# Rework of the start-up phase: bias handling in the conditioning MLP, placement of the first layer, and the split of set-up work among the engines

A Trainium2 kernel in raw Bass, reviewed for correctness before it was run.

## The reference

~~~python
import numpy as np
import jax
import jax.numpy as jnp
def _softmax(x, axis=-1):
    return jax.nn.softmax(x, axis=axis)
def _gelu(x):
    return jax.nn.gelu(x, approximate=True)
def _silu(x):
    return jax.nn.silu(x)
def _sigmoid(x):
    return jax.nn.sigmoid(x)
def _layernorm(x, axis=-1, eps=1e-05):
    m = jnp.mean(x, axis=axis, keepdims=True)
    v = jnp.var(x, axis=axis, keepdims=True)
    return (x - m) / jnp.sqrt(v + eps)
def _scatter_add(tgt, idx, src, axis=0):
    return tgt.at[idx].add(src)
def _segment_sum(src, seg, n):
    return jax.ops.segment_sum(src, seg, n)
kernel_name = 'mk_cond_resid_d2_seqx_r2_8d22db'
def setup_inputs(seed: int=0):
    np.random.seed(seed)
    _w = jnp.asarray
    def _rec_inputs():
        import jax
        import jax.numpy as jnp
        _rk = jax.random.key(seed)
        x = -0.000125 + 0.9999 * jax.random.normal(jax.random.fold_in(_rk, 1), (64, 128, 2048), jnp.float32)
        _lenS = 128 - jax.random.randint(jax.random.fold_in(_rk, 7), (64,), 0, max(1, 128 // 4) + 1, jnp.int32)
        _lenS2 = 128 - jax.random.randint(jax.random.fold_in(_rk, 8), (64,), 0, max(1, 128 // 4) + 1, jnp.int32)
        cond_128 = 0.0061147 + 1.02565 * jax.random.normal(jax.random.fold_in(_rk, 11), (64, 128), jnp.float32)
        fside_S_0 = -0.022604 + 0.987366 * jax.random.normal(jax.random.fold_in(_rk, 12), (128,), jnp.float32)
        return (x, cond_128, fside_S_0)
    x, cond_128, fside_S_0 = _rec_inputs()
    def _L0_cond_setup():
        import jax, jax.numpy as jnp
        import numpy as np
        from jax import lax
        N, C_IN, L = (32, 128, 2048)
        C_OUT, K, GROUPS = (128, 9, 4)
        C_DIM, PAD, STRIDE = (128, 4, 1)
        key = jax.random.key(seed)
        k1, k2, k3, k4, k5 = jax.random.split(key, 5)
        x = jax.random.normal(k1, (N, C_IN, L), dtype=jnp.float32)
        c = jax.random.normal(k2, (N, C_DIM), dtype=jnp.float32)
        weight = jax.random.normal(k3, (C_OUT, C_IN // GROUPS, K), dtype=jnp.float32)
        c_weight = jax.random.normal(k4, (C_OUT, C_DIM), dtype=jnp.float32)
        bias = jax.random.normal(k5, (C_OUT,), dtype=jnp.float32)
        return {'x': x, 'c': c, 'weight': weight, 'c_weight': c_weight, 'bias': bias}
    _L0_cond_all = _L0_cond_setup()
    _L0_cond_in = {k: v for k, v in _L0_cond_all.items() if k in ('weight', 'c_weight')}
    del _L0_cond_all
    def _L1_cond_setup():
        import jax, jax.numpy as jnp
        import numpy as np
        K = 8
        T = 1.0
        D_EMBD = 128
        IN_C = 128
        OUT_C = 128
        BS = 32
        H = 2048
        HID = 128
        key = jax.random.key(seed)
        ks = jax.random.split(key, 10)
        s = lambda fan_in: 1.0 / np.sqrt(fan_in)
        return {'x': jax.random.normal(ks[0], (BS, IN_C, H), dtype=jnp.float32), 'embedding': jax.random.normal(ks[1], (BS, D_EMBD), dtype=jnp.float32), 'W0': jax.random.normal(ks[2], (D_EMBD, HID), dtype=jnp.float32) * s(D_EMBD), 'b0': jnp.zeros((HID,), dtype=jnp.float32), 'W1': jax.random.normal(ks[3], (HID, HID), dtype=jnp.float32) * s(HID), 'b1': jnp.zeros((HID,), dtype=jnp.float32), 'W2': jax.random.normal(ks[4], (HID, K), dtype=jnp.float32) * s(HID), 'b2': jnp.zeros((K,), dtype=jnp.float32), 'weight': jax.random.normal(ks[5], (K, OUT_C, IN_C, 1), dtype=jnp.float32) * s(IN_C), 'bias_k': jax.random.normal(ks[6], (K, OUT_C), dtype=jnp.float32) * 0.1}
    _L1_cond_all = _L1_cond_setup()
    _L1_cond_in = {k: v for k, v in _L1_cond_all.items() if k in ('W0', 'b0', 'W1', 'b1', 'W2', 'b2', 'weight', 'bias_k')}
    del _L1_cond_all
    return {'x': x, 'cond_128': cond_128, 'fside_S_0': fside_S_0, 'L0_cond_weight': _L0_cond_in['weight'], 'L0_cond_c_weight': _L0_cond_in['c_weight'], 'L1_cond_W0': _L1_cond_in['W0'], 'L1_cond_b0': _L1_cond_in['b0'], 'L1_cond_W1': _L1_cond_in['W1'], 'L1_cond_b1': _L1_cond_in['b1'], 'L1_cond_W2': _L1_cond_in['W2'], 'L1_cond_b2': _L1_cond_in['b2'], 'L1_cond_weight': _L1_cond_in['weight'], 'L1_cond_bias_k': _L1_cond_in['bias_k']}
def reference(x, cond_128, fside_S_0, L0_cond_weight, L0_cond_c_weight, L1_cond_W0, L1_cond_b0, L1_cond_W1, L1_cond_b1, L1_cond_W2, L1_cond_b2, L1_cond_weight, L1_cond_bias_k):
    import jax
    import jax.numpy as jnp
    def _L0_cond_ref(x, c, weight, c_weight, bias):
        import jax, jax.numpy as jnp
        import numpy as np
        from jax import lax
        N, C_IN, L = (32, 128, 2048)
        C_OUT, K, GROUPS = (128, 9, 4)
        C_DIM, PAD, STRIDE = (128, 4, 1)
        out = lax.conv_general_dilated(x, weight, window_strides=(STRIDE,), padding=[(PAD, PAD)], dimension_numbers=('NCH', 'OIH', 'NCH'), feature_group_count=GROUPS)
        ctx = jnp.einsum('nd,od->no', c, c_weight)
        out = out + ctx[:, :, None] + bias[None, :, None]
        return out
    def _L1_cond_ref(x, embedding, W0, b0, W1, b1, W2, b2, weight, bias_k):
        import jax, jax.numpy as jnp
        import numpy as np
        K = 8
        T = 1.0
        D_EMBD = 128
        IN_C = 128
        OUT_C = 128
        BS = 32
        H = 2048
        HID = 128
        h = jax.nn.gelu(embedding @ W0 + b0, approximate=False)
        h = jax.nn.gelu(h @ W1 + b1, approximate=False)
        att = jax.nn.softmax((h @ W2 + b2) / T, axis=-1)
        agg_w = jnp.einsum('bk,koi->boi', att, weight[..., 0])
        agg_b = att @ bias_k
        out = jnp.einsum('boi,bih->boh', agg_w, x) + agg_b[:, :, None]
        return out
    x = x + _L0_cond_ref(x, cond_128, L0_cond_weight, L0_cond_c_weight, fside_S_0)
    x = x + _L1_cond_ref(x, cond_128, L1_cond_W0, L1_cond_b0, L1_cond_W1, L1_cond_b1, L1_cond_W2, L1_cond_b2, L1_cond_weight, L1_cond_bias_k)
    return x
_drawn_inputs = setup_inputs
def setup_inputs(seed=0):
    import zlib
    import numpy as np
    out = dict(_drawn_inputs(seed))
    spreads = {'L1_cond_b0': (0.0, 0.627), 'L1_cond_b1': (0.0, 0.436), 'L1_cond_b2': (0.0, 0.348)}
    factors = {'L1_cond_bias_k': 33.446}
    for name, (base, spread) in spreads.items():
        noise = np.random.default_rng([zlib.crc32(name.encode()), seed]).standard_normal(out[name].shape)
        drawn = base * np.exp(spread * noise) if base else spread * noise
        out[name] = jnp.asarray(drawn.astype(out[name].dtype))
    for name, factor in factors.items():
        out[name] = (out[name] * factor).astype(out[name].dtype)
    return out
~~~

## The kernel before

This version passed the check below.

~~~python
from contextlib import ExitStack
import concourse.bass as bass
from concourse import mybir
F32 = mybir.dt.float32
F32R = mybir.dt.float32r
ALU = mybir.AluOpType
ACT = mybir.ActivationFunctionType
AX = mybir.AxisListType
P = 128
PH = 4
U = 4
Q = 32
DMA = 16
AHEAD = 4
LAG = 2
MIX_LATE = 2
OFFSETS = (0, 4, 8, 1, 5, 9, 2, 6, 10, 3, 7, 11)
def after(sample, lag):
    n, k = sample
    return n + (k + lag) // U, (k + lag) % U
def number(sample):
    n, k = sample
    return n * U + k
def done(sample, each=1, lag=0):
    n, k = sample
    return n * (U * each) + (k + 1 + lag) * each
def buf(sample):
    return sample[1] % 2
def uses(sample):
    n, k = sample
    return n * (U // 2) + k // 2
def at_least(eng, sem, value):
    if isinstance(value, int) and value <= 0:
        return
    eng.wait_ge(sem, value)
def cond_resid_kernel(nc, x, cond, bias, conv_w, ctx_w, w0, b0, w1, b1, w2, b2, mix_w, mix_b, out):
    NS, C, T = x.shape
    CG, K = conv_w.shape[1:]
    G = C // CG
    NK = mix_b.shape[0]
    N = T // PH
    M = K + PH - 1
    ROUNDS = NS // U
    PC = NK + 1
    CONV, MIX = 3 * M, 3 * G
    STEPS = CONV + MIX
    assert C == P and CG == Q and G == PH and N == 512 and K == 2 * PH + 1 and NS % U == 0
    assert NK * NS == 512 and LAG * (G - 1) < MIX + 1
    with ExitStack() as stack:
        def sb(name, shape, dt=F32):
            return stack.enter_context(nc.sbuf_tensor(name, shape, dt))
        def sem(name):
            return stack.enter_context(nc.semaphore(name))
        def two(make, name, *args):
            return [make(f"{name}{k}", *args) for k in range(2)]
        x_in = two(sb, "x_in", [P, T])
        x_ph = two(sb, "x_ph", [P, PH, N])
        x_hi = two(sb, "x_hi", [P, PH, N + 2], F32R)
        x_lo = two(sb, "x_lo", [P, PH, N + 2], F32R)
        def x_inner(tile):
            return tile[:, :, 1:N + 1]
        def x_halo(tile):
            return tile[:, :, 0:N + 2:N + 1]
        def x_at(tile, rows, m):
            return tile[rows, m % PH, m // PH:m // PH + N]
        y_hi = [sb(f"y_hi{k}", [P, G, N], F32R) for k in range(U)]
        y_lo = [sb(f"y_lo{k}", [P, G, N], F32R) for k in range(U)]
        z_out = two(sb, "z_out", [P, T])
        par = [sb(f"par{k}", [P, PC]) for k in range(U)]
        mix_prod = sb("mix_prod", [P, NK, P])
        mix_sum_f = sb("mix_sum_f", [P, P])
        mix_f = sb("mix_f", [P, P])
        mix_parts = two(sb, "mix_parts", [P, 2, P], F32R)
        mix_rep = [sb(f"mix_rep{k}", [P, G, 2, P], F32R) for k in range(3)]
        mix_dram = [nc.dram_tensor(f"mix_dram{k}", [P, 2, P], F32, kind="Internal").ap() for k in range(2)]
        cw_hi = sb("cw_hi", [P, M, P], F32R)
        cw_lo = sb("cw_lo", [P, M, P], F32R)
        cw_nat = sb("cw_nat", [P, CG, K])
        wt_hi = sb("wt_hi", [P, K, Q], F32R)
        wt_lo = sb("wt_lo", [P, K, Q], F32R)
        ctxw_nat = sb("ctxw_nat", [P, P])
        cond_nat = sb("cond_nat", [NS, P])
        cond_t = sb("cond_t", [P, NS])
        ctxw_t = sb("ctxw_t", [P, P])
        w0_sb = sb("w0_sb", [P, P])
        w1_sb = sb("w1_sb", [P, P])
        w2_sb = sb("w2_sb", [P, NK])
        bias_row = sb("bias_row", [1, 3 * P + NK])
        zeros = sb("zeros", [1, 1])
        mixb_sb = sb("mixb_sb", [NK, P])
        mixw_nat = z_out[0][:, 0:NK * P].rearrange("o (k i) -> o k i", k=NK)
        mixw_t = sb("mixw_t", [P, NK, P])
        h1 = sb("h1", [P, NS])
        h2 = sb("h2", [P, NS])
        ident = sb("ident", [P, P])
        ones = sb("ones", [NS, P])
        spare = sb("spare", [1, 2])
        top = sb("top", [NS, 1])
        ntop = sb("ntop", [NS, 1])
        expd = sb("expd", [NS, NK])
        total = sb("total", [NS, 1])
        inv = sb("inv", [NS, 1])
        att = sb("att", [NS, NK])
        mixb_t = sb("mixb_t", [P, NK])
        aggb_prod = z_out[1][:, 0:NS * NK].rearrange("p (s k) -> p s k", k=NK)
        att_diag = z_out[1][0:NS, 1024:1024 + NS * NK].rearrange("p (s k) -> p s k", k=NK)
        ctx_c = sb("ctx_c", [P, NS])
        agg_b = sb("agg_b", [P, NS])
        table = sb("table", [P, NS, PC])
        ps = stack.enter_context(nc.psum_tensor("ps", [P, 8, 512], F32))
        y_ps = ps[:, 0:G, :]
        z_ps = ps[:, G:G + PH, :]
        wt_ps = ps[:, 0, 0:K * Q].rearrange("p (k o) -> p k o", k=K)
        zeros_made = sem("zeros_made")
        cond_loaded = sem("cond_loaded")
        first_loaded = sem("first_loaded")
        later_loaded = sem("later_loaded")
        mlp_loaded = sem("mlp_loaded")
        mixw_loaded = sem("mixw_loaded")
        conv_w_loaded = sem("conv_w_loaded")
        ident_made = sem("ident_made")
        consts_made = sem("consts_made")
        cw_cleared = sem("cw_cleared")
        halos_cleared = sem("halos_cleared")
        taps_turned = sem("taps_turned")
        wt_split = sem("wt_split")
        cw_hi_placed = sem("cw_hi_placed")
        cw_lo_placed = sem("cw_lo_placed")
        cond_turned = sem("cond_turned")
        cond_copied = sem("cond_copied")
        mixw_turned = sem("mixw_turned")
        mixw_copied = sem("mixw_copied")
        mlp_mm = sem("mlp_mm")
        mlp_act = sem("mlp_act")
        soft = sem("soft")
        ctx_mm = sem("ctx_mm")
        ctx_made = sem("ctx_made")
        ctx_mix_mm = sem("ctx_mix_mm")
        att_mm = sem("att_mm")
        table_made = sem("table_made")
        x_loaded = two(sem, "x_loaded")
        x_split_ph = sem("x_split_ph")
        x_first_phase = sem("x_first_phase")
        x_hi_made = sem("x_hi_made")
        x_lo_made = sem("x_lo_made")
        y_ready = sem("y_ready")
        y_hi_made = sem("y_hi_made")
        y_lo_made = sem("y_lo_made")
        par_made = sem("par_made")
        par_first = sem("par_first")
        prod_made = sem("prod_made")
        mix_sum = sem("mix_sum")
        mix_hi_made = sem("mix_hi_made")
        mix_made = sem("mix_made")
        mix_stored = two(sem, "mix_stored")
        mix_loaded = two(sem, "mix_loaded")
        z_ready = sem("z_ready")
        z_read = sem("z_read")
        z_last_read = two(sem, "z_last_read")
        z_stored = two(sem, "z_stored")
        def exists(sample):
            n, _ = sample
            return not isinstance(n, int) or 0 <= n < ROUNDS
        def is_sample(s, b):
            return isinstance(s[0], int) and number(s) == b
        def pipeline(eng, slot):
            last = ROUNDS - 1
            for s in range(2 * U):
                slot((s // U, s % U))
            with eng.Fori(2, last) as n:
                for k in range(U):
                    slot((n, k))
            for s in range(U * last, NS + 3):
                slot((s // U, s % U))
        def y_at(s):
            return z_ps if is_sample(s, 1) else y_ps
        def z_at(s):
            return y_ps if is_sample(s, NS - 2) else z_ps
        def rep_at(s):
            return mix_rep[2 if is_sample(s, NS - 1) else buf(s)]
        block = stack.enter_context(nc.Block())
        @block.sync
        def _(sp):
            def ahead(*values):
                for v in values:
                    if not isinstance(v, int):
                        sp.compute_val(v)
                return values
            def load(s):
                if not exists(s):
                    return
                b, taken = ahead(number(s), done(s, lag=-3))
                if is_sample(s, 2):
                    sp.wait_ge(x_lo_made, 1)
                at_least(sp, x_split_ph, taken)
                sp.dma_start(x_in[buf(s)][:, :], x[b, :, :]).then_inc(x_loaded[buf(s)], DMA)
            def store_mix(s):
                if not exists(s):
                    return
                b = buf(s)
                made, taken = ahead(done(s), DMA * G * uses(s))
                sp.wait_ge(mix_made, made)
                at_least(sp, mix_loaded[b], taken)
                sp.dma_start(mix_dram[b][:, :, :], mix_parts[b][:, :, :].bitcast(F32)).then_inc(mix_stored[b], DMA)
            def load_mix(s):
                if not exists(s):
                    return
                b = buf(s)
                stored, mixed = ahead(DMA * (uses(s) + 1), done(s, PH, lag=-2))
                sp.wait_ge(mix_stored[b], stored)
                if not is_sample(s, NS - 1):
                    at_least(sp, z_ready, mixed)
                for r in range(PH):
                    sp.dma_start(rep_at(s)[Q * r:Q * r + Q, :, :, :].bitcast(F32).rearrange("c g h o -> c g (h o)"),
                                 mix_dram[b].rearrange("(g c) h o -> c g (h o)", g=G)).then_inc(mix_loaded[b], DMA)
            def store(s):
                if not exists(s) or is_sample(s, NS - 1):
                    return
                b, read = ahead(number(s), done(s, 2))
                sp.wait_ge(z_read, read)
                sp.dma_start(out[b, :, :], z_out[buf(s)][:, :]).then_inc(z_stored[buf(s)], DMA)
            sp.dma_start(cw_nat[:, :, :], conv_w[:, :, :]).then_inc(conv_w_loaded, DMA)
            load((0, 0))
            for to, of in (
                (ctxw_nat[:, :], ctx_w[:, :]),
                (mixb_sb[:, :], mix_b[:, :]),
                (bias_row[:, 0:P], bias.rearrange("(a c) -> a c", a=1)),
            ):
                sp.dma_start(to, of).then_inc(later_loaded, DMA)
            sp.dma_start(mixw_nat[:, :, :], mix_w.rearrange("k o i a -> o k (i a)")).then_inc(mixw_loaded, DMA)
            sp.wait_ge(mlp_loaded, DMA * 4)
            load((0, 1))
            load((0, 2))
            load((0, 3))
            def slot(s):
                load_mix(after(s, -1))
                store(after(s, -3))
                load(after(s, AHEAD))
                store_mix(s)
            pipeline(sp, slot)
            for h in range(2):
                sp.wait_ge(z_last_read[h], 2)
                sp.dma_start(out[NS - 1, :, h * (T // 2):(h + 1) * (T // 2)],
                             z_out[(NS - 1) % 2][:, h * (T // 2):(h + 1) * (T // 2)]).then_inc(z_stored[(NS - 1) % 2], DMA)
            sp.wait_ge(z_stored[0], DMA * (NS // 2))
            sp.wait_ge(z_stored[1], DMA * (NS // 2 + 1))
        @block.tensor
        def _(pe):
            def keep_warm(times):
                for _ in range(times):
                    pe.matmul(ps[:, 3, :], y_hi[U - 1][:, 0, 0:P], y_hi[U - 1][:, 0, :], start=True, stop=True)
            def add_bias(out, part):
                return pe.matmul(out, bias_row[:, part * P:part * P + P], ones[0:1, 0:NS], start=False, stop=True)
            pe.wait_ge(zeros_made, 2)
            keep_warm(4)
            pe.wait_ge(ident_made, 2)
            pe.wait_ge(conv_w_loaded, DMA)
            for k in range(K):
                for g in range(G):
                    rows = slice(Q * g, Q * g + Q)
                    mm = pe.matmul(wt_ps[rows, k, :], cw_nat[rows, :, k], ident[rows, rows],
                                   start=True, stop=k != K // 2)
                if k == K // 2:
                    for g in range(G):
                        rows = slice(Q * g, Q * g + Q)
                        mm = pe.matmul(wt_ps[rows, k, :], ident[rows, rows], ident[rows, rows],
                                       start=False, stop=True)
            mm.then_inc(taps_turned, 1)
            def second_layer():
                pe.wait_ge(mlp_act, 1)
                pe.wait_ge(mlp_loaded, DMA * 4)
                pe.matmul(ps[:, 5, 0:NS], w1_sb[:, :], h1[:, :], start=True, stop=False)
                add_bias(ps[:, 5, 0:NS], 2).then_inc(mlp_mm, 1)
            def turn_mixw():
                pe.wait_ge(later_loaded, DMA * 3)
                pe.transpose(ps[:, 4, 3 * P:3 * P + NK], mixb_sb[:, :], ident[0:NK, 0:NK])
                pe.transpose(ps[:, 4, P:2 * P], ctxw_nat[:, :], ident[:, :]).then_inc(cond_turned, 1)
                pe.wait_ge(mixw_loaded, DMA)
                for k in range(NK):
                    mm = pe.transpose(ps[:, 6 + k // 4, k % 4 * P:k % 4 * P + P], mixw_nat[:, k, :], ident[:, :])
                mm.then_inc(mixw_turned, 1)
            def third_layer():
                pe.wait_ge(mlp_act, 2)
                pe.matmul(ps[0:NS, 5, 0:NK], h2[:, :], w2_sb[:, :], start=True, stop=False)
                pe.matmul(ps[0:NS, 5, 0:NK], ones[0:1, 0:NS], bias_row[:, 3 * P:3 * P + NK], start=False, stop=True).then_inc(mlp_mm, 1)
            def attention():
                pe.wait_ge(soft, 6)
                pe.matmul(ps[:, 5, :], ones[:, :], att_diag.rearrange("p s k -> p (s k)"),
                          start=True, stop=True).then_inc(att_mm, 1)
            def context():
                pe.wait_ge(cond_copied, 3)
                pe.matmul(ps[:, 4, 0:NS], ctxw_t[:, :], cond_t[:, :], start=True, stop=False)
                add_bias(ps[:, 4, 0:NS], 0).then_inc(ctx_mm, 1)
            def context_mixed():
                pe.wait_ge(mixw_copied, 1)
                pe.wait_ge(ctx_made, 1)
                for k in range(NK):
                    mm = pe.matmul(ps[:, 6, k * NS:(k + 1) * NS], mixw_t[:, k, :], ctx_c[:, :], start=True, stop=True)
                mm.then_inc(ctx_mix_mm, 1)
            between = {1: second_layer, 4: third_layer, 6: turn_mixw, 11: context, 13: attention, 22: context_mixed}
            def conv_step(s, g, i):
                if not exists(s):
                    return
                rows = slice(Q * g, Q * g + Q)
                if i == 0:
                    if g == 0:
                        if is_sample(s, 0):
                            pe.wait_ge(x_first_phase, 1)
                        else:
                            pe.wait_ge(x_hi_made, done(s))
                    if is_sample(s, 1):
                        if g == 0:
                            pe.wait_ge(table_made, 2)
                    elif is_sample(s, 2):
                        pe.wait_ge(y_lo_made, g + 1)
                    elif not is_sample(s, 0):
                        pe.wait_ge(y_lo_made, done(s, G, lag=-2) + g + 1)
                if g == 0 and i in (6, 12) and is_sample(s, 0):
                    pe.wait_ge(x_first_phase, i // 6 + 1)
                if g == 0 and i == 18 and is_sample(s, 0):
                    pe.wait_ge(x_hi_made, 1)
                if g == 0 and i == 2 * M:
                    pe.wait_ge(x_lo_made, done(s))
                if i < 2 * M:
                    m, w, xx = OFFSETS[i // 2], (cw_hi, cw_lo)[i % 2], x_hi
                else:
                    m, w, xx = OFFSETS[i - 2 * M], cw_hi, x_lo
                mm = pe.matmul(y_at(s)[:, g, :], w[rows, m, :], x_at(xx[buf(s)], rows, m),
                               start=i == 0, stop=i == CONV - 1)
                if i == CONV - 1:
                    mm.then_inc(y_ready, 1)
            def mix_step(s, r, i):
                if not exists(s):
                    return
                rows = slice(Q * r, Q * r + Q)
                if i == 0:
                    if r == 0:
                        pe.wait_ge(mix_loaded[buf(s)], DMA * G * (uses(s) + 1))
                    if is_sample(s, 0):
                        pe.wait_ge(y_lo_made, G + r + 1)
                    elif is_sample(s, NS - 2):
                        pe.wait_ge(y_lo_made, G * (NS - 1) + r + 1)
                    elif is_sample(s, NS - 1):
                        if r % 2 == 0:
                            pe.wait_ge(z_read, 2 * (NS - 3) + r // 2 + 1)
                        if r == 0:
                            pe.wait_ge(y_lo_made, G * NS)
                    elif r % 2 == 0:
                        pe.wait_ge(z_read, done(s, 2, lag=-2) + r // 2 + 1)
                if i < 2 * G:
                    g, h, yy = i // 2, i % 2, y_hi
                else:
                    g, h, yy = i - 2 * G, 0, y_lo
                mm = pe.matmul(z_at(s)[:, r, :], rep_at(s)[rows, g, h, :], yy[s[1]][rows, g, :],
                               start=i == 0, stop=i == MIX - 1)
                if i == MIX - 1:
                    mm.then_inc(z_ready, 1)
            def steps(s):
                if isinstance(s[0], int) and number(s) < MIX_LATE:
                    return CONV
                if isinstance(s[0], int) and number(s) >= NS:
                    return MIX
                return CONV + MIX
            def step(s, t, i):
                if steps(s) == MIX:
                    mix_step(after(s, -MIX_LATE), t, i)
                elif i < CONV:
                    conv_step(s, t, i)
                else:
                    mix_step(after(s, -MIX_LATE), t, i - CONV)
            def slot(s):
                for i in range(steps(s)):
                    if is_sample(s, 0) and i in between:
                        between[i]()
                    for t in range(PH):
                        if i >= LAG * t:
                            step(s, t, i - LAG * t)
                        elif not is_sample(s, 0):
                            step(after(s, -1), t, i - LAG * t + steps(after(s, -1)))
            keep_warm(3)
            pe.wait_ge(cond_loaded, DMA)
            pe.transpose(ps[:, 4, 0:NS], cond_nat[:, :], ident[0:NS, 0:NS]).then_inc(cond_turned, 1)
            keep_warm(2)
            pe.wait_ge(first_loaded, DMA * 2)
            pe.wait_ge(consts_made, 1)
            pe.wait_ge(cond_copied, 1)
            pe.matmul(ps[:, 5, 0:NS], w0_sb[:, :], cond_t[:, :], start=True, stop=False)
            add_bias(ps[:, 5, 0:NS], 1).then_inc(mlp_mm, 1)
            keep_warm(3)
            pe.wait_ge(cw_hi_placed, PH)
            pe.wait_ge(cw_lo_placed, PH)
            pe.wait_ge(halos_cleared, 4)
            pipeline(pe, slot)
        @block.scalar
        def _(act):
            def split_phases(s):
                if not exists(s):
                    return
                act.wait_ge(x_loaded[buf(s)], DMA * (uses(s) + 1))
                at_least(act, x_lo_made, done(s, lag=-2))
                nc.scalar.activation(x_ph[buf(s)][:, :, :], x_in[buf(s)][:, :].rearrange("c (n q) -> c q n", q=PH),
                                     ACT.Copy).then_inc(x_split_ph, 1)
            def round_phase(q):
                return nc.scalar.activation(x_inner(x_hi[0])[:, q, :],
                                            x_in[0][:, :].rearrange("c (n q) -> c q n", q=PH)[:, q, :], ACT.Copy)
            def round_y(s, g):
                if not exists(s):
                    return
                act.wait_ge(y_ready, done(s, G, lag=-1) + g + 1)
                if g == 0:
                    at_least(act, z_ready, done(s, PH, lag=-U))
                nc.scalar.activation(y_hi[s[1]][:, g, :], y_at(s)[:, g, :], ACT.Copy).then_inc(y_hi_made, 1)
            def take_z(s, h):
                if not exists(s) or is_sample(s, NS - 1):
                    return
                act.wait_ge(z_ready, done(s, PH, lag=-1) + 2 * h + 2)
                if h == 0:
                    act.wait_ge(par_made, done(s))
                    at_least(act, z_stored[buf(s)], DMA * uses(s))
                pair = slice(2 * h, 2 * h + 2)
                nc.scalar.activation(z_out[buf(s)][:, :].rearrange("c (n q) -> c n q", q=PH)[:, :, pair],
                                     z_at(s)[:, pair, :].rearrange("c q n -> c n q"),
                                     ACT.Identity, bias=par[s[1]][:, NK:NK + 1]).then_inc(z_read, 1)
            act.wait_ge(zeros_made, 1)
            nc.scalar.activation(spare[0:1, 0:1], zeros[:, :], ACT.Gelu)
            for to, of, loaded in (
                (cond_nat[:, :], cond[:, :], cond_loaded),
                (w0_sb[:, :], w0[:, :], first_loaded),
                (bias_row[:, P:2 * P], b0.rearrange("(a c) -> a c", a=1), first_loaded),
                (w1_sb[:, :], w1[:, :], mlp_loaded),
                (bias_row[:, 2 * P:3 * P], b1.rearrange("(a c) -> a c", a=1), mlp_loaded),
                (w2_sb[:, :], w2[:, :], mlp_loaded),
                (bias_row[:, 3 * P:3 * P + NK], b2.rearrange("(a k) -> a k", a=1), mlp_loaded),
            ):
                act.dma_start(to, of).then_inc(loaded, DMA)
            act.wait_ge(x_loaded[0], DMA)
            round_phase(0).then_inc(x_first_phase, 1)
            act.wait_ge(mlp_mm, 1)
            nc.scalar.activation(h1[:, :], ps[:, 5, 0:NS], ACT.Gelu).then_inc(mlp_act, 1)
            round_phase(1).then_inc(x_first_phase, 1)
            act.wait_ge(mlp_mm, 2)
            nc.scalar.activation(h2[:, :], ps[:, 5, 0:NS], ACT.Gelu).then_inc(mlp_act, 1)
            round_phase(2).then_inc(x_first_phase, 1)
            nc.scalar.activation(spare[0:1, 1:2], zeros[:, :], ACT.Exp)
            act.wait_ge(soft, 2)
            nc.scalar.activation(expd[:, :], ps[0:NS, 5, 0:NK], ACT.Exp, bias=ntop[:, 0:1]).then_inc(mlp_act, 1)
            round_phase(3).then_inc(x_hi_made, 1)
            split_phases((0, 1))
            def slot(s):
                take_z(after(s, -3), 0)
                take_z(after(s, -3), 1)
                split_phases(after(s, 2))
                for g in range(G):
                    round_y(s, g)
            pipeline(act, slot)
            act.wait_ge(par_made, NS)
            act.wait_ge(z_stored[(NS - 1) % 2], DMA * (NS // 2 - 1))
            act.wait_ge(z_ready, PH * (NS - 1) + 2)
            for h in range(2):
                n = slice(h * (N // 2), (h + 1) * (N // 2))
                nc.scalar.activation(z_out[(NS - 1) % 2][:, :].rearrange("c (n q) -> c n q", q=PH)[:, n, 0:2],
                                     z_ps[:, 0:2, n].rearrange("c q n -> c n q"),
                                     ACT.Identity, bias=par[U - 1][:, NK:NK + 1]).then_inc(z_last_read[h], 1)
        @block.vector
        def _(dve):
            def round_x(s):
                if not exists(s):
                    return
                dve.wait_ge(x_split_ph, done(s, lag=-1))
                at_least(dve, y_ready, done(s, G, lag=-2))
                nc.vector.tensor_copy(x_inner(x_hi[buf(s)]), x_ph[buf(s)][:, :, :]).then_inc(x_hi_made, 1)
            def rest_x(s):
                if not exists(s):
                    return
                dve.wait_ge(x_hi_made, done(s))
                nc.vector.tensor_tensor(x_inner(x_lo[buf(s)]), x_ph[buf(s)][:, :, :],
                                        x_inner(x_hi[buf(s)]).bitcast(F32), ALU.subtract).then_inc(x_lo_made, 1)
            def rest_y(s, g):
                if not exists(s):
                    return
                dve.wait_ge(y_hi_made, done(s, G, lag=-1) + g + 1)
                if g == 0:
                    at_least(dve, z_ready, done(s, PH, lag=-U))
                nc.vector.tensor_tensor(y_lo[s[1]][:, g, :], y_at(s)[:, g, :], y_hi[s[1]][:, g, :].bitcast(F32),
                                        ALU.subtract).then_inc(y_lo_made, 1)
            nc.vector.memset(zeros[:, :], 0.0).then_inc(zeros_made, 1)
            nc.vector.memset(y_hi[U - 1][:, 0, :].bitcast(F32), 0.0).then_inc(zeros_made, 1)
            dve.wait_ge(taps_turned, 1)
            nc.vector.tensor_copy(wt_hi[:, :, :], wt_ps).then_inc(wt_split, 1)
            dve.wait_ge(wt_split, 1)
            nc.vector.tensor_tensor(wt_lo[:, :, :], wt_ps, wt_hi[:, :, :].bitcast(F32),
                                    ALU.subtract).then_inc(wt_split, 1)
            dve.wait_ge(cond_turned, 1)
            nc.vector.tensor_copy(cond_t[:, :], ps[:, 4, 0:NS]).then_inc(cond_copied, 1)
            dve.wait_ge(wt_split, 2)
            dve.wait_ge(cw_cleared, 2)
            for r in range(PH):
                nc.vector.tensor_copy(cw_lo[:, r:r + K, Q * r:Q * r + Q], wt_lo[:, :, :].bitcast(F32)
                                      ).then_inc(cw_lo_placed, 1)
            dve.wait_ge(mlp_mm, 3)
            nc.vector.tensor_reduce(top[:, :], ps[0:NS, 5, 0:NK], AX.X, ALU.max).then_inc(soft, 1)
            dve.wait_ge(soft, 1)
            nc.vector.tensor_scalar(ntop[:, :], top[:, :], -1.0, None, ALU.mult).then_inc(soft, 1)
            dve.wait_ge(cond_turned, 2)
            nc.vector.tensor_copy(ctxw_t[:, :], ps[:, 4, P:2 * P]).then_inc(cond_copied, 1)
            nc.vector.tensor_copy(mixb_t[:, :], ps[:, 4, 3 * P:3 * P + NK]).then_inc(cond_copied, 1)
            dve.wait_ge(mlp_act, 3)
            nc.vector.tensor_reduce(total[:, :], expd[:, :], AX.X, ALU.add).then_inc(soft, 1)
            dve.wait_ge(soft, 3)
            nc.vector.reciprocal(inv[:, :], total[:, :]).then_inc(soft, 1)
            dve.wait_ge(soft, 4)
            nc.vector.tensor_scalar(att[:, :], expd[:, :], inv[:, 0:1], None, ALU.mult).then_inc(soft, 1)
            dve.wait_ge(soft, 5)
            nc.vector.tensor_tensor(att_diag, ident[0:NS, 0:NS].unsqueeze(2).broadcast_to([NS, NS, NK]),
                                    att[:, :].unsqueeze(1).broadcast_to([NS, NS, NK]), ALU.mult).then_inc(soft, 1)
            dve.wait_ge(mixw_turned, 1)
            nc.vector.tensor_copy(mixw_t[:, :, :].rearrange("i k o -> i (k o)"),
                                  ps[:, 6:8, :].rearrange("i b n -> i (b n)")).then_inc(mixw_copied, 1)
            dve.wait_ge(ctx_mm, 1)
            nc.vector.tensor_copy(ctx_c[:, :], ps[:, 4, 0:NS]).then_inc(ctx_made, 1)
            dve.wait_ge(att_mm, 1)
            nc.vector.tensor_copy(table[:, :, 0:NK], ps[:, 5, :].rearrange("p (s k) -> p s k", k=NK)
                                  ).then_inc(table_made, 1)
            round_x((0, 1))
            dve.wait_ge(ctx_mix_mm, 1)
            dve.wait_ge(cond_copied, 3)
            nc.vector.tensor_tensor(aggb_prod, ps[:, 6, :].rearrange("p (k s) -> p s k", k=NK),
                                    mixb_t[:, :].unsqueeze(1).broadcast_to([P, NS, NK]),
                                    ALU.add).then_inc(table_made, 1)
            dve.wait_ge(x_lo_made, 1)
            rest_x((0, 1))
            def finish_table():
                dve.wait_ge(table_made, 2)
                nc.vector.tensor_tensor(aggb_prod, aggb_prod, table[:, :, 0:NK], ALU.mult).then_inc(table_made, 1)
                dve.wait_ge(table_made, 3)
                nc.vector.tensor_reduce(agg_b[:, :], aggb_prod, AX.X, ALU.add).then_inc(table_made, 1)
                dve.wait_ge(table_made, 4)
                nc.vector.tensor_tensor(table[:, :, NK:NK + 1].rearrange("p s a -> p (s a)"), agg_b[:, :],
                                        ctx_c[:, :], ALU.add).then_inc(table_made, 1)
            def slot(s):
                if not is_sample(s, 0):
                    round_x(after(s, 1))
                    rest_x(after(s, 1))
                for g in range(G):
                    rest_y(s, g)
                if is_sample(s, 0):
                    finish_table()
            pipeline(dve, slot)
            dve.wait_ge(par_made, NS)
            dve.wait_ge(z_stored[(NS - 1) % 2], DMA * (NS // 2 - 1))
            dve.wait_ge(z_ready, PH * NS)
            for h in range(2):
                n = slice(h * (N // 2), (h + 1) * (N // 2))
                nc.vector.tensor_scalar(z_out[(NS - 1) % 2][:, :].rearrange("c (n q) -> c n q", q=PH)[:, n, 2:4],
                                        z_ps[:, 2:4, n].rearrange("c q n -> c n q"),
                                        par[U - 1][:, NK:NK + 1], None, ALU.add).then_inc(z_last_read[h], 1)
        @block.gpsimd
        def _(pool):
            nc.gpsimd.memset(ident[:, :], 0.0).then_inc(ident_made, 1)
            pool.wait_ge(ident_made, 1)
            nc.gpsimd.affine_select(out=ident[:, :], in_=ident[:, :], compare_op=ALU.not_equal, fill=1.0,
                                    base=0, pattern=[[-1, P]], channel_multiplier=1).then_inc(ident_made, 1)
            nc.gpsimd.memset(ones[:, :], 1.0).then_inc(consts_made, 1)
            for part in (cw_hi, cw_lo):
                nc.gpsimd.memset(part[:, :, :].bitcast(F32), 0.0).then_inc(cw_cleared, 1)
            for part in (x_hi, x_lo):
                for k in range(2):
                    nc.gpsimd.memset(x_halo(part[k]).bitcast(F32), 0.0).then_inc(halos_cleared, 1)
            pool.wait_ge(wt_split, 1)
            pool.wait_ge(cw_cleared, 1)
            for r in range(PH):
                nc.gpsimd.tensor_copy(cw_hi[:, r:r + K, Q * r:Q * r + Q], wt_hi[:, :, :].bitcast(F32)
                                      ).then_inc(cw_hi_placed, 1)
            def rest_half(h):
                pair = slice(2 * h, 2 * h + 2)
                return nc.gpsimd.tensor_tensor(x_inner(x_lo[0])[:, pair, :],
                                               x_in[0][:, :].rearrange("c (n q) -> c q n", q=PH)[:, pair, :],
                                               x_inner(x_hi[0])[:, pair, :].bitcast(F32), ALU.subtract)
            pool.wait_ge(x_first_phase, 2)
            rest_half(0)
            pool.wait_ge(x_hi_made, 1)
            rest_half(1).then_inc(x_lo_made, 1)
            def mix_matrix(s):
                if not exists(s):
                    return
                at_least(pool, z_read, done(s, 2, lag=-U))
                if is_sample(s, 0):
                    nc.gpsimd.tensor_copy(par[0][:, 0:NK], table[:, 0, 0:NK]).then_inc(par_first, 1)
                    pool.wait_ge(par_first, 1)
                else:
                    nc.gpsimd.tensor_copy(par[s[1]][:, :], table[:, number(s), :]).then_inc(par_made, 1)
                    pool.wait_ge(par_made, done(s))
                for k in range(0, NK, NK // 2):
                    ks = slice(k, k + NK // 2)
                    nc.gpsimd.tensor_tensor(mix_prod[:, ks, :], mixw_t[:, ks, :],
                                            par[s[1]][:, ks].unsqueeze(2).broadcast_to([P, NK // 2, P]),
                                            ALU.mult).then_inc(prod_made, 1)
                pool.wait_ge(prod_made, done(s, 2))
                for n, half in enumerate((4, 2)):
                    nc.gpsimd.tensor_tensor(mix_prod[:, 0:half, :], mix_prod[:, 0:half, :],
                                            mix_prod[:, half:2 * half, :], ALU.add).then_inc(mix_sum, 1)
                    pool.wait_ge(mix_sum, done(s, 3, lag=-1) + n + 1)
                nc.gpsimd.tensor_tensor(mix_sum_f[:, :], mix_prod[:, 0, :], mix_prod[:, 1, :],
                                        ALU.add).then_inc(mix_sum, 1)
                pool.wait_ge(mix_sum, done(s, 3))
                nc.gpsimd.tensor_tensor(mix_f[:, :], mix_sum_f[:, :], ident[:, :], ALU.add)
                at_least(pool, mix_stored[buf(s)], DMA * uses(s))
                nc.gpsimd.tensor_tensor(mix_parts[buf(s)][:, 0, :], mix_sum_f[:, :], ident[:, :],
                                        ALU.add).then_inc(mix_hi_made, 1)
                pool.wait_ge(mix_hi_made, done(s))
                nc.gpsimd.tensor_tensor(mix_parts[buf(s)][:, 1, :], mix_f[:, :],
                                        mix_parts[buf(s)][:, 0, :].bitcast(F32),
                                        ALU.subtract).then_inc(mix_made, 1)
                pool.wait_ge(mix_made, done(s))
                if is_sample(s, 0):
                    pool.wait_ge(table_made, 5)
                    nc.gpsimd.tensor_copy(par[0][:, NK:PC], table[:, 0, NK:PC]).then_inc(par_made, 1)
            pool.wait_ge(table_made, 1)
            pool.wait_ge(mixw_copied, 1)
            pipeline(pool, mix_matrix)
_INS = ["x", "cond_128", "fside_S_0", "L0_cond_weight", "L0_cond_c_weight", "L1_cond_W0", "L1_cond_b0",
        "L1_cond_W1", "L1_cond_b1", "L1_cond_W2", "L1_cond_b2", "L1_cond_weight", "L1_cond_bias_k"]
def kernel(**inputs):
    import numpy as np
    import concourse.bacc as bacc
    from concourse.bass_utils import run_bass_kernel_spmd
    nc = bacc.Bacc("TRN2", target_bir_lowering=False, num_devices=1)
    arrays, args = {}, []
    for name in _INS:
        a = np.ascontiguousarray(inputs[name])
        arrays[f"in_{name}_dram"] = a
        args.append(nc.dram_tensor(f"in_{name}_dram", a.shape, mybir.dt.from_np(a.dtype), kind="ExternalInput").ap())
    shape = inputs["x"].shape
    args.append(nc.dram_tensor("out_dram", shape, F32, kind="ExternalOutput").ap())
    cond_resid_kernel(nc, *args)
    r = run_bass_kernel_spmd(nc, [arrays], core_ids=[0])
    return r.results[0]["out_dram"]
~~~

## The change

The change shortens the time before the first sample's convolution begins. The three 128-long biases are loaded as rows, turned into columns by one transpose, and applied as per-partition operands by ScalarE and VectorE, so rank-1 bias matmuls are no longer needed for them. The first MLP layer moves in among sample 0's convolution steps. The `cw_lo` copies are shared by VectorE and ScalarE, and sample 0's low-part subtraction moves from GpSimd to VectorE.

~~~diff
--- before.py
+++ after.py
@@ -84,9 +84,11 @@
         ctxw_t = sb("ctxw_t", [P, P])
         w0_sb = sb("w0_sb", [P, P])
         w1_sb = sb("w1_sb", [P, P])
         w2_sb = sb("w2_sb", [P, NK])
-        bias_row = sb("bias_row", [1, 3 * P + NK])
+        bias_rows = sb("bias_rows", [3, P])
+        b2_sb = sb("b2_sb", [1, NK])
+        cols = sb("cols", [P, 3])
         zeros = sb("zeros", [1, 1])
         mixb_sb = sb("mixb_sb", [NK, P])
         mixw_nat = z_out[0][:, 0:NK * P].rearrange("o (k i) -> o k i", k=NK)
         mixw_t = sb("mixw_t", [P, NK, P])
@@ -113,8 +115,9 @@
         wt_ps = ps[:, 0, 0:K * Q].rearrange("p (k o) -> p k o", k=K)
         zeros_made = sem("zeros_made")
         cond_loaded = sem("cond_loaded")
         first_loaded = sem("first_loaded")
+        biases_loaded = sem("biases_loaded")
         later_loaded = sem("later_loaded")
         mlp_loaded = sem("mlp_loaded")
         mixw_loaded = sem("mixw_loaded")
         conv_w_loaded = sem("conv_w_loaded")
@@ -220,16 +223,13 @@
                 sp.wait_ge(z_read, read)
                 sp.dma_start(out[b, :, :], z_out[buf(s)][:, :]).then_inc(z_stored[buf(s)], DMA)
             sp.dma_start(cw_nat[:, :, :], conv_w[:, :, :]).then_inc(conv_w_loaded, DMA)
             load((0, 0))
-            for to, of in (
-                (ctxw_nat[:, :], ctx_w[:, :]),
-                (mixb_sb[:, :], mix_b[:, :]),
-                (bias_row[:, 0:P], bias.rearrange("(a c) -> a c", a=1)),
-            ):
-                sp.dma_start(to, of).then_inc(later_loaded, DMA)
+            sp.dma_start(bias_rows[0:1, :], bias.rearrange("(a c) -> a c", a=1)).then_inc(biases_loaded, DMA)
+            sp.dma_start(ctxw_nat[:, :], ctx_w[:, :]).then_inc(later_loaded, DMA)
+            sp.dma_start(mixb_sb[:, :], mix_b[:, :]).then_inc(later_loaded, DMA)
+            sp.wait_ge(x_loaded[0], DMA)
             sp.dma_start(mixw_nat[:, :, :], mix_w.rearrange("k o i a -> o k (i a)")).then_inc(mixw_loaded, DMA)
-            sp.wait_ge(mlp_loaded, DMA * 4)
             load((0, 1))
             load((0, 2))
             load((0, 3))
             def slot(s):
@@ -248,10 +248,8 @@
         def _(pe):
             def keep_warm(times):
                 for _ in range(times):
                     pe.matmul(ps[:, 3, :], y_hi[U - 1][:, 0, 0:P], y_hi[U - 1][:, 0, :], start=True, stop=True)
-            def add_bias(out, part):
-                return pe.matmul(out, bias_row[:, part * P:part * P + P], ones[0:1, 0:NS], start=False, stop=True)
             pe.wait_ge(zeros_made, 2)
             keep_warm(4)
             pe.wait_ge(ident_made, 2)
             pe.wait_ge(conv_w_loaded, DMA)
@@ -265,15 +263,18 @@
                         rows = slice(Q * g, Q * g + Q)
                         mm = pe.matmul(wt_ps[rows, k, :], ident[rows, rows], ident[rows, rows],
                                        start=False, stop=True)
             mm.then_inc(taps_turned, 1)
+            def first_layer():
+                pe.wait_ge(first_loaded, DMA)
+                pe.wait_ge(cond_copied, 2)
+                pe.matmul(ps[:, 5, 0:NS], w0_sb[:, :], cond_t[:, :], start=True, stop=True).then_inc(mlp_mm, 1)
             def second_layer():
                 pe.wait_ge(mlp_act, 1)
-                pe.wait_ge(mlp_loaded, DMA * 4)
-                pe.matmul(ps[:, 5, 0:NS], w1_sb[:, :], h1[:, :], start=True, stop=False)
-                add_bias(ps[:, 5, 0:NS], 2).then_inc(mlp_mm, 1)
+                pe.wait_ge(mlp_loaded, DMA * 3)
+                pe.matmul(ps[:, 5, 0:NS], w1_sb[:, :], h1[:, :], start=True, stop=True).then_inc(mlp_mm, 1)
             def turn_mixw():
-                pe.wait_ge(later_loaded, DMA * 3)
+                pe.wait_ge(later_loaded, DMA * 2)
                 pe.transpose(ps[:, 4, 3 * P:3 * P + NK], mixb_sb[:, :], ident[0:NK, 0:NK])
                 pe.transpose(ps[:, 4, P:2 * P], ctxw_nat[:, :], ident[:, :]).then_inc(cond_turned, 1)
                 pe.wait_ge(mixw_loaded, DMA)
                 for k in range(NK):
@@ -281,24 +282,24 @@
                 mm.then_inc(mixw_turned, 1)
             def third_layer():
                 pe.wait_ge(mlp_act, 2)
                 pe.matmul(ps[0:NS, 5, 0:NK], h2[:, :], w2_sb[:, :], start=True, stop=False)
-                pe.matmul(ps[0:NS, 5, 0:NK], ones[0:1, 0:NS], bias_row[:, 3 * P:3 * P + NK], start=False, stop=True).then_inc(mlp_mm, 1)
+                pe.wait_ge(consts_made, 1)
+                pe.matmul(ps[0:NS, 5, 0:NK], ones[0:1, 0:NS], b2_sb[:, :], start=False, stop=True).then_inc(mlp_mm, 1)
             def attention():
                 pe.wait_ge(soft, 6)
                 pe.matmul(ps[:, 5, :], ones[:, :], att_diag.rearrange("p s k -> p (s k)"),
                           start=True, stop=True).then_inc(att_mm, 1)
             def context():
-                pe.wait_ge(cond_copied, 3)
-                pe.matmul(ps[:, 4, 0:NS], ctxw_t[:, :], cond_t[:, :], start=True, stop=False)
-                add_bias(ps[:, 4, 0:NS], 0).then_inc(ctx_mm, 1)
+                pe.wait_ge(cond_copied, 4)
+                pe.matmul(ps[:, 4, 0:NS], ctxw_t[:, :], cond_t[:, :], start=True, stop=True).then_inc(ctx_mm, 1)
             def context_mixed():
                 pe.wait_ge(mixw_copied, 1)
                 pe.wait_ge(ctx_made, 1)
                 for k in range(NK):
                     mm = pe.matmul(ps[:, 6, k * NS:(k + 1) * NS], mixw_t[:, k, :], ctx_c[:, :], start=True, stop=True)
                 mm.then_inc(ctx_mix_mm, 1)
-            between = {1: second_layer, 4: third_layer, 6: turn_mixw, 11: context, 13: attention, 22: context_mixed}
+            between = {1: first_layer, 3: second_layer, 6: third_layer, 9: turn_mixw, 11: context, 13: attention, 22: context_mixed}
             def conv_step(s, g, i):
                 if not exists(s):
                     return
                 rows = slice(Q * g, Q * g + Q)
@@ -378,16 +379,11 @@
                         elif not is_sample(s, 0):
                             step(after(s, -1), t, i - LAG * t + steps(after(s, -1)))
             keep_warm(3)
             pe.wait_ge(cond_loaded, DMA)
-            pe.transpose(ps[:, 4, 0:NS], cond_nat[:, :], ident[0:NS, 0:NS]).then_inc(cond_turned, 1)
-            keep_warm(2)
-            pe.wait_ge(first_loaded, DMA * 2)
-            pe.wait_ge(consts_made, 1)
-            pe.wait_ge(cond_copied, 1)
-            pe.matmul(ps[:, 5, 0:NS], w0_sb[:, :], cond_t[:, :], start=True, stop=False)
-            add_bias(ps[:, 5, 0:NS], 1).then_inc(mlp_mm, 1)
-            keep_warm(3)
+            pe.transpose(ps[:, 4, 0:NS], cond_nat[:, :], ident[0:NS, 0:NS])
+            pe.wait_ge(biases_loaded, DMA * 3)
+            pe.transpose(ps[:, 4, P:P + 3], bias_rows[:, :], ident[0:3, 0:3]).then_inc(cond_turned, 1)
             pe.wait_ge(cw_hi_placed, PH)
             pe.wait_ge(cw_lo_placed, PH)
             pe.wait_ge(halos_cleared, 4)
             pipeline(pe, slot)
@@ -424,23 +420,29 @@
             act.wait_ge(zeros_made, 1)
             nc.scalar.activation(spare[0:1, 0:1], zeros[:, :], ACT.Gelu)
             for to, of, loaded in (
                 (cond_nat[:, :], cond[:, :], cond_loaded),
+                (bias_rows[1:2, :], b0.rearrange("(a c) -> a c", a=1), biases_loaded),
+                (bias_rows[2:3, :], b1.rearrange("(a c) -> a c", a=1), biases_loaded),
                 (w0_sb[:, :], w0[:, :], first_loaded),
-                (bias_row[:, P:2 * P], b0.rearrange("(a c) -> a c", a=1), first_loaded),
                 (w1_sb[:, :], w1[:, :], mlp_loaded),
-                (bias_row[:, 2 * P:3 * P], b1.rearrange("(a c) -> a c", a=1), mlp_loaded),
                 (w2_sb[:, :], w2[:, :], mlp_loaded),
-                (bias_row[:, 3 * P:3 * P + NK], b2.rearrange("(a k) -> a k", a=1), mlp_loaded),
+                (b2_sb[:, :], b2.rearrange("(a k) -> a k", a=1), mlp_loaded),
             ):
                 act.dma_start(to, of).then_inc(loaded, DMA)
+            act.wait_ge(wt_split, 2)
+            act.wait_ge(cw_cleared, 2)
+            for r in (2, 3):
+                nc.scalar.activation(cw_lo[:, r:r + K, Q * r:Q * r + Q], wt_lo[:, :, :].bitcast(F32), ACT.Copy
+                                     ).then_inc(cw_lo_placed, 1)
             act.wait_ge(x_loaded[0], DMA)
             round_phase(0).then_inc(x_first_phase, 1)
+            round_phase(1).then_inc(x_first_phase, 1)
+            act.wait_ge(cond_copied, 2)
             act.wait_ge(mlp_mm, 1)
-            nc.scalar.activation(h1[:, :], ps[:, 5, 0:NS], ACT.Gelu).then_inc(mlp_act, 1)
-            round_phase(1).then_inc(x_first_phase, 1)
+            nc.scalar.activation(h1[:, :], ps[:, 5, 0:NS], ACT.Gelu, bias=cols[:, 1:2]).then_inc(mlp_act, 1)
             act.wait_ge(mlp_mm, 2)
-            nc.scalar.activation(h2[:, :], ps[:, 5, 0:NS], ACT.Gelu).then_inc(mlp_act, 1)
+            nc.scalar.activation(h2[:, :], ps[:, 5, 0:NS], ACT.Gelu, bias=cols[:, 2:3]).then_inc(mlp_act, 1)
             round_phase(2).then_inc(x_first_phase, 1)
             nc.scalar.activation(spare[0:1, 1:2], zeros[:, :], ACT.Exp)
             act.wait_ge(soft, 2)
             nc.scalar.activation(expd[:, :], ps[0:NS, 5, 0:NK], ACT.Exp, bias=ntop[:, 0:1]).then_inc(mlp_act, 1)
@@ -483,21 +485,29 @@
                     at_least(dve, z_ready, done(s, PH, lag=-U))
                 nc.vector.tensor_tensor(y_lo[s[1]][:, g, :], y_at(s)[:, g, :], y_hi[s[1]][:, g, :].bitcast(F32),
                                         ALU.subtract).then_inc(y_lo_made, 1)
             nc.vector.memset(zeros[:, :], 0.0).then_inc(zeros_made, 1)
-            nc.vector.memset(y_hi[U - 1][:, 0, :].bitcast(F32), 0.0).then_inc(zeros_made, 1)
+            nc.vector.memset(y_hi[U - 1][:, 0, :].bitcast(F32), 1.0).then_inc(zeros_made, 1)
             dve.wait_ge(taps_turned, 1)
             nc.vector.tensor_copy(wt_hi[:, :, :], wt_ps).then_inc(wt_split, 1)
             dve.wait_ge(wt_split, 1)
             nc.vector.tensor_tensor(wt_lo[:, :, :], wt_ps, wt_hi[:, :, :].bitcast(F32),
                                     ALU.subtract).then_inc(wt_split, 1)
+            dve.wait_ge(wt_split, 2)
+            dve.wait_ge(cw_cleared, 2)
+            for r in (0, 1):
+                nc.vector.tensor_copy(cw_lo[:, r:r + K, Q * r:Q * r + Q], wt_lo[:, :, :].bitcast(F32)
+                                      ).then_inc(cw_lo_placed, 1)
             dve.wait_ge(cond_turned, 1)
             nc.vector.tensor_copy(cond_t[:, :], ps[:, 4, 0:NS]).then_inc(cond_copied, 1)
-            dve.wait_ge(wt_split, 2)
-            dve.wait_ge(cw_cleared, 2)
-            for r in range(PH):
-                nc.vector.tensor_copy(cw_lo[:, r:r + K, Q * r:Q * r + Q], wt_lo[:, :, :].bitcast(F32)
-                                      ).then_inc(cw_lo_placed, 1)
+            nc.vector.tensor_copy(cols[:, :], ps[:, 4, P:P + 3]).then_inc(cond_copied, 1)
+            def rest_half(h):
+                pair = slice(2 * h, 2 * h + 2)
+                return nc.vector.tensor_tensor(x_inner(x_lo[0])[:, pair, :],
+                                               x_in[0][:, :].rearrange("c (n q) -> c q n", q=PH)[:, pair, :],
+                                               x_inner(x_hi[0])[:, pair, :].bitcast(F32), ALU.subtract)
+            dve.wait_ge(x_first_phase, 2)
+            rest_half(0)
             dve.wait_ge(mlp_mm, 3)
             nc.vector.tensor_reduce(top[:, :], ps[0:NS, 5, 0:NK], AX.X, ALU.max).then_inc(soft, 1)
             dve.wait_ge(soft, 1)
             nc.vector.tensor_scalar(ntop[:, :], top[:, :], -1.0, None, ALU.mult).then_inc(soft, 1)
@@ -515,20 +525,21 @@
                                     att[:, :].unsqueeze(1).broadcast_to([NS, NS, NK]), ALU.mult).then_inc(soft, 1)
             dve.wait_ge(mixw_turned, 1)
             nc.vector.tensor_copy(mixw_t[:, :, :].rearrange("i k o -> i (k o)"),
                                   ps[:, 6:8, :].rearrange("i b n -> i (b n)")).then_inc(mixw_copied, 1)
+            dve.wait_ge(x_hi_made, 1)
+            rest_half(1).then_inc(x_lo_made, 1)
             dve.wait_ge(ctx_mm, 1)
-            nc.vector.tensor_copy(ctx_c[:, :], ps[:, 4, 0:NS]).then_inc(ctx_made, 1)
+            nc.vector.tensor_scalar(ctx_c[:, :], ps[:, 4, 0:NS], cols[:, 0:1], None, ALU.add).then_inc(ctx_made, 1)
             dve.wait_ge(att_mm, 1)
             nc.vector.tensor_copy(table[:, :, 0:NK], ps[:, 5, :].rearrange("p (s k) -> p s k", k=NK)
                                   ).then_inc(table_made, 1)
             round_x((0, 1))
             dve.wait_ge(ctx_mix_mm, 1)
-            dve.wait_ge(cond_copied, 3)
+            dve.wait_ge(cond_copied, 4)
             nc.vector.tensor_tensor(aggb_prod, ps[:, 6, :].rearrange("p (k s) -> p s k", k=NK),
                                     mixb_t[:, :].unsqueeze(1).broadcast_to([P, NS, NK]),
                                     ALU.add).then_inc(table_made, 1)
-            dve.wait_ge(x_lo_made, 1)
             rest_x((0, 1))
             def finish_table():
                 dve.wait_ge(table_made, 2)
                 nc.vector.tensor_tensor(aggb_prod, aggb_prod, table[:, :, 0:NK], ALU.mult).then_inc(table_made, 1)
@@ -570,17 +581,8 @@
             pool.wait_ge(cw_cleared, 1)
             for r in range(PH):
                 nc.gpsimd.tensor_copy(cw_hi[:, r:r + K, Q * r:Q * r + Q], wt_hi[:, :, :].bitcast(F32)
                                       ).then_inc(cw_hi_placed, 1)
-            def rest_half(h):
-                pair = slice(2 * h, 2 * h + 2)
-                return nc.gpsimd.tensor_tensor(x_inner(x_lo[0])[:, pair, :],
-                                               x_in[0][:, :].rearrange("c (n q) -> c q n", q=PH)[:, pair, :],
-                                               x_inner(x_hi[0])[:, pair, :].bitcast(F32), ALU.subtract)
-            pool.wait_ge(x_first_phase, 2)
-            rest_half(0)
-            pool.wait_ge(x_hi_made, 1)
-            rest_half(1).then_inc(x_lo_made, 1)
             def mix_matrix(s):
                 if not exists(s):
                     return
                 at_least(pool, z_read, done(s, 2, lag=-U))
~~~

## The check

The check is the build for the chip, then a run in the instruction-level simulator with its race detector on. The run must end, and the outputs must be finite and agree with the reference within bounds. The ways it can end:

A. it passes
B. a data race: two accesses to the same memory (SBUF, PSUM or DRAM) that nothing orders, a PSUM bank conflict among them
C. a semaphore race: a wait that different increments can meet, or an increment or clear that is not ordered with a wait and can change what the wait sees
D. deadlock or hang: instructions wait on each other for ever, whether the build finds the cycle, the simulator stops, or the run times out
E. NaN or inf turns up in an output or on the way
F. wrong values: finite, but they differ from the reference by more than the check allows
G. a read of memory that was never written or still holds another tile's data, or an access out of bounds
H. the build refuses the kernel: no space, an operand or instruction that the hardware rules do not allow, or a check of the builder such as low-precision accumulation
I. the chip stops the program with an error

## The review, before the run

**DMA counts.**
- `biases_loaded` gets one DMA from the sync queue and two from the scalar queue. The only wait is `DMA * 3`, the full total, so no subset can meet it.
- `first_loaded` now carries only `w0`, and the wait is `DMA`.
- `mlp_loaded` carries `w1`, `w2` and `b2`, and the wait is `DMA * 3`. That wait also covers `b2_sb` for `third_layer`.
- `later_loaded` carries two DMAs, and the wait is `DMA * 2`.
- `sp.wait_ge(x_loaded[0], DMA)` sees only load 0. Load 2 is issued later, behind `x_lo_made`.

**`cond_copied`.** The VectorE order is `cond_t` (1), `cols` (2), `ctxw_t` (3), `mixb_t` (4).
- `first_layer` and ScalarE wait for 2. `context` and the `aggb_prod` step wait for 4.
- VectorE's own read of `cols[:, 0:1]` sits behind `ctx_mm`, which follows the tensor engine's wait for 4. The same-engine read-after-write is therefore ordered.

**PSUM banks.**
- Bank 4 takes the `cond` transpose in columns 0–63 and the bias transpose in columns 128–130 before `cond_turned` reaches 1. `turn_mixw` rewrites columns 128–255 only after `first_layer` has waited for `cond_copied` 2.
- The second transpose may clear written bits but leaves data alone, and nothing accumulates there.
- Bank 5 alternates matmul and activation through `mlp_mm` and `mlp_act`.
- Bank 0 holds `wt_ps`. Convolution starts there only after `cw_lo_placed` is 4, which implies `wt_split` 2.
- Bank 3's warm-up sums are overwritten by a `start=True` matmul, so the fill of 1.0 is harmless.

**`cw_lo`.** VectorE writes r = 0, 1 and ScalarE writes r = 2, 3, in disjoint 32-column blocks. Both wait for `wt_split` 2 and `cw_cleared` 2. The tensor engine waits for all four increments.

**Low part of sample 0.** `rest_half(0)` waits for `x_first_phase` 2, now posted before the first Gelu. `rest_half(1)` waits for `x_hi_made` 1.
- `rest_half(0)` has no increment of its own. The later `x_lo_made` on the same in-order engine covers it, as it did on GpSimd.
- Load 2 overwrites `x_in[0]` only after `x_lo_made` 1, when all six reads are done.
- The halo memset touches columns 0 and 513 and the subtraction touches 1–512. The old kernel already had ScalarE writing `x_hi[0]`'s interior unordered with that memset.

**Deadlock trace.**
- Step 0 needs phase 0. Step 1 needs `w0` and `cond_copied` 2, which depends on an earlier transpose.
- Step 3 needs `mlp_act` 1, which needs `x` and `mlp_mm` 1. Step 6 needs `mlp_act` 2.
- VectorE then reaches `soft` 2 and waits for `cond_turned` 2, supplied at step 9. Step 11 needs `cond_copied` 4.
- Step 12 needs phase 2, which ScalarE rounds right after `h2`.
- Step 13 needs `soft` 6, reached through `mlp_act` 3. Step 18 needs `round_phase(3)`.
- Step 22 needs `ctx_made`. Before it VectorE waits only for `mixw_turned` (step 9), `x_hi_made` and `ctx_mm` (step 11).
- Step 24 needs `x_lo_made` 1, posted before `ctx_c`. No cycle appears.
- The sync queue issues `mixw` before its wait on `x_lo_made`, so `mixw_loaded` cannot be starved.

**Values and layout.** Rows 0, 1, 2 are `bias`, `b0`, `b1`, and the columns are used in that order. `h1` and `h2` have the hidden unit on the partition, so a `[P, 1]` activation bias is right. ScalarE computes `func(scale * in + bias)`, as the Trainium skill's "ScalarE: Activation LUTs" page states. `ctx_c` adds `bias` per output channel. `b2` varies along the free dimension and correctly remains a rank-1 matmul, with `consts_made` awaited.

**Build.** The transpose has K = 3 and N = 3 in fp32. The neighbouring `mixb_sb` transpose with K = N = 8 has the same form. SBUF use falls, because the 1568-byte `bias_row` goes. No reference to `bias_row` or `add_bias` remains.

**Least trusted place.** It is the moved `rest_half` pair, where one increment stands for two writes. The two-queue `biases_loaded` comes next. Both close on the lines above.

Chances: A 89%, B 4%, C 2%, D 1.5%, E 0.5%, F 1%, G 0.5%, H 1%, I 0.5%.

Forecast: A

## The result

The version passed the check. It also gave the right result on a Trainium2 chip.

## Which parts matter

Each of these was run through the same check:

- the change without its part at lines 487 to 520 (from `nc.vector.memset(y_hi[U - 1][:, 0, :].bitcast(F32), 0.0).then_inc(zero`) of the kernel before: failed with a data race ("RaceCondition: Single-core race (core 0) / WRITE(cw_lo) without proper synchronization with prior op WRITE(cw_lo) which is Activation instruction #9, but this WRITE is only synchronized with Activation instructions through #0. / Prior Instruction I-3784 : ACT Activation wait:S[cw_cleared]>=2 out=[dt.float32r@cw_lo_set+320:[[1536, 128], [128, 9], [1, 32]]] in=[dt.float32@wt_lo_set:[[288, 128], [1, 288]], 0, 1, 0] func=ActivationFunctionType.Copy  update:S[cw_lo_placed]++1")

## Why

**`cw_lo` is written by two engines.** VectorE now writes `for r in (0, 1):` and ScalarE writes `for r in (2, 3):`. Each slice `cw_lo[:, r:r + K, Q * r:Q * r + Q]` has its own 32 columns, so the two engines need no order between them. Both wait for `wt_split` 2 and `cw_cleared` 2, and the tensor engine waits for `cw_lo_placed` at the full total of 4.

The run without the VectorE part decides this point. With the old `for r in range(PH):` back, both engines write r = 2 and r = 3. The tool reports "WRITE(cw_lo) without proper synchronization with prior op WRITE(cw_lo) which is Activation instruction #9". Its offset of 320 is 2·128 + 2·32, the r = 2 block. Both engines would store the same numbers there, so the fault is the missing order. Six increments would also let the wait of 4 pass early (not run).

**The bias columns.** The transpose into `ps[:, 4, P:P + 3]` posts `cond_turned`. VectorE then writes `cols`, raising `cond_copied` to 2, and ScalarE waits for 2 before `bias=cols[:, 1:2]`. The extra increment shifts every later count, and both old waits for 3 became 4. Leaving `context` at 3 would have released it after `ctxw_t` (the third increment) instead of after `mixb_t`, so its matmul could have written bank 4 while VectorE still read the `mixb_t` columns there, and the `aggb_prod` wait at 3 would no longer by itself have covered `mixb_t` (not run).

**Bank 4 is used again.** `turn_mixw` writes columns 128–255, where the bias columns stood. It comes at step 9. `first_layer`, at step 1 of the same in-order engine, has already waited for `cond_copied` 2, so VectorE has read them.

**The low part of sample 0.** `rest_half(0)` waits for `x_first_phase` 2 and `rest_half(1)` for `x_hi_made` 1. The single `x_lo_made` increment hangs on the second half. It therefore stands for both halves, and for the end of ScalarE's reads of `x_in[0]`. Load 2 waits for it. On the first half it would have let load 2 overwrite `x_in[0]` too early (not run).

The removed `dve.wait_ge(x_lo_made, 1)` before `rest_x((0, 1))` kept GpSimd's increment ahead of VectorE's. Both increments are now VectorE's, in program order, so it is no longer needed.

**Order on VectorE.** `rest_half(1)` stands after the softmax. Ahead of the `top` reduction it would deadlock. VectorE would stop at `x_hi_made`. That increment is on ScalarE's `round_phase(3)`, which stands after `act.wait_ge(soft, 2)`. VectorE's increments of `soft` would come only after its own stop (not run).

**Order on the sync queue.** The `mixw_nat` load stands before `load((0, 2))`, which waits for `x_lo_made`. VectorE waits for `mixw_turned` before `rest_half(1)`, so the opposite order would close a cycle (not run).

**Not settled.** The only part left out spans several changes and stopped at its first race. It says nothing of the bias columns, the renumbered waits or the moved subtraction one by one; those rest on reading. No time was shown.

## On a chip

A simulator pass leaves open what depends on real timing. The Trainium skill's page "VectorE: DVE Perf Modes" reports stale same-engine reads on trn2 without a semaphore, and here `cols[:, 0:1]` is read only behind `ctx_mm`, which follows the wait for `cond_copied` 4. The version is reported right on a Trainium2 chip, but nothing shown says how many runs that covers.

## The review in hindsight

The forecast of A was right. The deciding step was the trace of sample 0 by step number, with semaphore counts redone after the added `cols` increment: 1 to 4 for `cond_copied`, and waits of 2 and 4.

The `cw_lo` paragraph also named what the left-out run later bore out: "in disjoint 32-column blocks". That run raced once the VectorE side went back to all four blocks.

There is one real gap. The review never mentions that `dve.wait_ge(x_lo_made, 1)` was deleted before `rest_x((0, 1))`. With the first increment still on GpSimd, that deletion would have left two engines raising one semaphore in no fixed order. It is harmless only because `rest_half(1)` moved to VectorE, a step the review should have written out.

Its least trusted place was the `rest_half` pair. The only left-out run stopped at `cw_lo`, so it neither supports nor contradicts that ranking.

## What to carry to other kernels

When a loop of writes is divided between two engines, check that the ranges are disjoint and that the old owner's range really shrank; the run with the VectorE side put back raced on `cw_lo`. The consumer's wait should be the full total of both engines' increments. When an increment is added or moved to another engine, recount every wait on that semaphore, including waits that the change deletes.
